# A change to a kernel

A Trainium2 kernel in raw Bass. Each change is traced through the code before it is run; then its result is given, and at the end why.

## The inputs

From the reference program:

~~~python
kernel_name = 'mk_xattn_ffn_d1_seqx_r4_7d4b97'
~~~

The reference program's inputs, by name, type and shape:

~~~text
x: float32 [4, 1024, 256]
ctx_1024: float32 [4, 77, 256]
mask_BxS2_bk0: bool [4, 77]
L0_xattn_Wq: float32 [256, 256]
L0_xattn_bq: float32 [256]
L0_xattn_Wk: float32 [256, 256]
L0_xattn_bk: float32 [256]
L0_xattn_Wv: float32 [256, 256]
L0_xattn_bv: float32 [256]
L0_xattn_Wo: float32 [256, 256]
L0_xattn_bo: float32 [256]
L0_ffn_Wr: float32 [256, 8]
L0_ffn_W1: float32 [8, 256, 1024]
L0_ffn_W2: float32 [8, 1024, 256]
~~~

## The kernel

This version passes the check below. Parts that the changes do not touch are left out, as marked.

~~~python
from contextlib import ExitStack
import numpy as np
import concourse.bass as bass
from concourse import mybir
from concourse.alu_op_type import AluOpType as ALU
F32 = mybir.dt.float32
BF16 = mybir.dt.bfloat16
I32 = mybir.dt.int32
U8 = mybir.dt.uint8
ACT = mybir.ActivationFunctionType
AX = mybir.AxisListType
P = 128
B, S, D = 4, 1024, 256
H = 16
DH = D // H
SK = 77
E, FF = 8, 1024
TOK = B * S
CAP = int(1.25 * TOK / E)
KD = D // P
HH = H // KD
HQ = HH // 2
TPG = 4
GT = TPG * P
NG = TOK // GT
GPB = S // GT
CH = -(-HH * SK // P)
PAD = (CH * P - HH * SK)
FC = FF // P
SC = CAP // P
CW = CAP // 2
ROW = D + 4
MEAN, RSTD, GATE, TOKEN = D, D + 1, D + 2, D + 3
EPS = 1e-5
MASKED = -3.0e38
FAR = 65536.0
GPI = 2
def wait(eng, sem, value):
    if isinstance(value, int) and value <= 0:
        return
    eng.wait_ge(sem, value)
class Stage:
    def __init__(self, pair, parity):
        self.pair, self.parity = pair, parity
    def count(self, per, more=0):
        if isinstance(self.pair, int):
            return per * (GPI * self.pair + self.parity) + more
        return self.pair * (GPI * per) + (per * self.parity + more)
    def turns(self, per, more=0):
        return self.pair * per + more
def pipeline(eng, step):
    def at(g):
        return Stage(g // GPI, g % GPI) if 0 <= g < NG else None
    def peeled(g):
        step(at(g + 1), at(g), at(g - 1), at(g - 2))
    for g in range(-1, GPI):
        peeled(g)
    with eng.Fori(1, NG // GPI - 1) as pair:
        for par in range(GPI):
            stages = []
            for lag in (-1, 0, 1, 2):
                q = (par - lag) % GPI
                stages.append(Stage(pair + (par - lag - q) // GPI, q))
            step(*stages)
    for g in range(NG - GPI, NG + 2):
        peeled(g)
def experts(eng, step):
    step(Stage(0, 0), Stage(0, 1))
    step(Stage(0, 1), Stage(1, 0))
    with eng.Fori(1, E // GPI - 1) as pair:
        step(Stage(pair, 0), Stage(pair, 1))
        step(Stage(pair, 1), Stage(pair + 1, 0))
    step(Stage(E // GPI - 1, 0), Stage(E // GPI - 1, 1))
    step(Stage(E // GPI - 1, 1), None)
def xattn_moe(nc, x, ctxT, mask, wqT, bq, wkT, bk, wvT, bv, woT, bo, wr, w1, w2, out):
    ctx = ExitStack()
    with ctx:
        def sb(name, shape, dt=F32):
            return ctx.enter_context(nc.sbuf_tensor(name, shape, dt))
        def sem(name):
            return ctx.enter_context(nc.semaphore(name))
        slots_dram = nc.dram_tensor("slot_rows", (E * CAP, ROW), F32, kind="Internal").ap()
        ident = sb("ident", [P, P])
        before = sb("before", [P, P], BF16)
        ones = sb("ones", [P, P], BF16)
        headmask = sb("headmask", [P, HH])
        zeros = sb("zeros", [P, ROW])
        token_no = sb("token_no", [P, TOK // P])
        rank = sb("rank", [P, TPG, E])
        neg_half = sb("neg_half", [P, TPG])
# ... lines 91 to 101 left out
        mask_row = sb("mask_row", [P, B, HQ * SK], BF16)
        x_sb = sb("x_sb", [P, TOK // P, D])
        kT = sb("kT", [P, KD, B * SK])
        kblk_mem = sb("kblk_mem", [P, B * KD * HH * SK])
# ... lines 106 to 135 left out
        onehot = sb("onehot", [P, TPG, E], BF16)
        taken = sb("taken", [P, E], BF16)
        group_taken = sb("group_taken", [P, E])
        posm = sb("posm", [P, TPG, E])
# ... lines 140 to 145 left out
        slotf = sb("slotf", [P, TPG])
        slot = [sb(f"slot{i}", [P, TPG], I32) for i in range(GPI)]
        drop, drs, scale_b, shift_b = (sb(f"base_{i}", [P, TPG]) for i in range(4))
        kblk = kblk_mem[:, :].rearrange("p (b m h k) -> p b m h k", b=B, m=KD, h=HH)
        kflat = kblk_mem[:, :].rearrange("p (b m c) -> p b m c", b=B, m=KD)
        vblk = vblk_mem[:, :].rearrange("p (b c n) -> p b c n", b=B, c=KD * CH)
        probsT = [t[:, :].rearrange("p (c n) -> p c n", c=KD * CH) for t in probsT_mem]
        w_mem = [vblk_mem, kblk_mem]
        w1_sb = [m[:, 0:KD * FF].rearrange("p (k f) -> p k f", k=KD) for m in w_mem]
        w2_sb = [m[:, KD * FF:KD * FF + FC * D].rearrange("p (c d) -> p c d", c=FC) for m in w_mem]
        hidden = probsT_mem[0][:, 0:FC * CAP].rearrange("p (c s) -> p c s", c=FC)
        spare = probsT_mem[1]
        t_slots = spare[:, 0:SC * D].rearrange("p (s d) -> p s d", s=SC)
        tT_slots = spare[:, SC * D:2 * SC * D].rearrange("p (k s) -> p k s", k=KD)
        y_sb = [spare[:, (2 + i) * SC * D:(3 + i) * SC * D].rearrange("p (s d) -> p s d", s=SC) for i in range(GPI)]
        x_flat = x_sb[:, :, :].rearrange("p t d -> p (t d)")
        srow = [x_flat[:, i * SC * ROW:(i + 1) * SC * ROW].rearrange("p (s r) -> p s r", s=SC) for i in range(GPI)]
        empty = sb("empty", [P, SC])
        dest = [sb(f"dest{i}", [P, SC], I32) for i in range(GPI)]
        sc_ps = ctx.enter_context(nc.psum_tensor("sc_ps", [P, 4, 512], F32))
        pt = [ctx.enter_context(nc.psum_tensor(f"pt{i}", [P, 512], F32)) for i in range(2)]
        wk = [ctx.enter_context(nc.psum_tensor(f"wk{i}", [P, 512], F32)) for i in range(2)]
        scores = sc_ps[:, :, 0:HQ * SK].rearrange("p q (h k) -> p q h k", h=HQ)
        kv_loaded = sem("kv_loaded")
        w_attn_loaded = sem("w_attn_loaded")
        x_loaded = [sem(f"x_loaded{i}") for i in range(GPI)]
        v_placed = sem("v_placed")
        slots_zeroed = sem("slots_zeroed")
        rows_free = sem("rows_free")
        rows_sent = [sem(f"rows_sent{i}") for i in range(GPI)]
        base_stored = sem("base_stored")
        w_loaded = [sem(f"w_loaded{i}") for i in range(GPI)]
        srow_loaded = [sem(f"srow_loaded{i}") for i in range(GPI)]
        y_sent = [sem(f"y_sent{i}") for i in range(GPI)]
        consts_set = sem("consts_set")
        consts_cut = sem("consts_cut")
# ... lines 182 to 212 left out
        proj_ps = sem("proj_ps")
        x1_ready = sem("x1_ready")
        bn2_done = sem("bn2_done")
        moments2 = sem("moments2")
# ... lines 217 to 219 left out
        tT_ready = sem("tT_ready")
        lgT_ps = sem("lgT_ps")
        lgT_ready = sem("lgT_ready")
        logits_ps = sem("logits_ps")
        choice_step = sem("choice_step")
        lsh_ready = sem("lsh_ready")
        lexp_ready = sem("lexp_ready")
        onehot_ready = sem("onehot_ready")
        taken_ready = sem("taken_ready")
        prefix_ps = sem("prefix_ps")
        posm_ready = sem("posm_ready")
        place_step = sem("place_step")
        route_ready = sem("route_ready")
        base_step = sem("base_step")
        base_ready = sem("base_ready")
        t_slots_ready = sem("t_slots_ready")
        empty_ready = sem("empty_ready")
        dest_ready = sem("dest_ready")
        tT_slots_ps = sem("tT_slots_ps")
        tT_slots_ready = sem("tT_slots_ready")
        hidden_ps = sem("hidden_ps")
        hidden_ready = [sem(f"hidden_ready{i}") for i in range(2)]
        y_ps = sem("y_ps")
        y_ready = sem("y_ready")
        x_tiles = x.rearrange("b s d -> (b s) d").rearrange("(t p) d -> p t d", p=P)
        out_rows = out.rearrange("b s d -> (b s) d")
        out_tiles = out_rows.rearrange("(t p) d -> p t d", p=P)
        V_PARTS = KD * (HH + sum(1 for h in range(HH) if h * SK // P != ((h + 1) * SK - 1) // P))
        ATTN_W_LOADS = 5
        KV_LOADS = 6
        def group(s, j=0, n=TPG):
            if isinstance(s.pair, int):
                t = TPG * (GPI * s.pair + s.parity) + j
                return slice(t, t + n)
            return bass.ds(s.pair * (GPI * TPG) + (TPG * s.parity + j), n)
        block = ctx.enter_context(nc.Block())
        waits_passed = sem("waits_passed")
        def wait_alone(eng, sem, value):
            wait(eng, sem, value)
            if not isinstance(value, int):
                eng.sem_inc(waits_passed, 1)
        @block.sync
        def _(sp):
            def load_x(s):
                wait(sp, x_loaded[s.parity], s.turns(16))
                sp.dma_start(x_sb[:, group(s), :], x_tiles[:, group(s), :]).then_inc(x_loaded[s.parity], 16)
            sp.sem_inc(base_stored, 16)
            load_x(Stage(0, 0))
            sp.dma_start(wq_sb[:, :, :], wqT.rearrange("(k p) n -> p k n", p=P)).then_inc(w_attn_loaded, 16)
            sp.dma_start(bq_sb[:, :], bq[:, :]).then_inc(w_attn_loaded, 16)
            load_x(Stage(0, 1))
# ... lines 271 to 273 left out
            sp.dma_start(wr_sb[:, :, 0:E], wr.rearrange("(k p) e -> p k e", p=P)).then_inc(w_attn_loaded, 16)
            with sp.Fori(1, NG // GPI) as pair:
                for par in range(GPI):
                    load_x(Stage(pair, par))
            sp.wait_ge(v_nat_ready, B // 2)
            sp.wait_ge(vblk_zeroed, 1)
# ... lines 280 to 290 left out
            sp.dma_start(slots_dram.rearrange("(p s) r -> p s r", p=P),
                         zeros[:, None, :].broadcast_to([P, E * CAP // P, ROW])).then_inc(slots_zeroed, 16)
            def load_weights(e, number):
                sp.dma_start(w1_sb[e.parity], w1[number].rearrange("e (k p) f -> p (e k) f", p=P)).then_inc(w_loaded[e.parity], 16)
                sp.dma_start(w2_sb[e.parity], w2[number].rearrange("e (c p) d -> p (e c) d", p=P)).then_inc(w_loaded[e.parity], 16)
            def step(nxt, cur, prev, old):
                if old:
                    wait(sp, base_ready, old.count(1, 2))
                    sp.dma_start(out_tiles[:, group(old), :], base[:, :, :]).then_inc(base_stored, 16)
            pipeline(sp, step)
            sp.wait_ge(v_now_ready, B)
            load_weights(Stage(0, 0), slice(0, 1))
            sp.wait_ge(scores_ready, TOK // P)
            load_weights(Stage(0, 1), slice(1, 2))
            def load_slots(e):
                if isinstance(e.pair, int):
                    n = (GPI * e.pair + e.parity) * CAP
                    src = slots_dram[n:n + CAP, :]
                else:
                    src = slots_dram[bass.ds(e.pair * (GPI * CAP) + e.parity * CAP, CAP), :]
                wait(sp, y_ready, e.count(SC, -SC))
                sp.dma_start(srow[e.parity], src.rearrange("(s p) r -> p s r", p=P)).then_inc(srow_loaded[e.parity], 16)
            for par in range(GPI):
                sp.wait_ge(rows_sent[par], 16 * TOK // P // GPI)
            for par in range(GPI):
                load_slots(Stage(0, par))
            with sp.Fori(1, E // GPI) as pair:
                for par in range(GPI):
                    e = Stage(pair, par)
                    load_slots(e)
                    wait(sp, y_ps, e.count(SC, -SC))
                    load_weights(e, bass.ds(pair * GPI + par, 1))
            sp.wait_ge(base_stored, 16 * (NG + 1))
        @block.gpsimd
        def _(pool):
# ... lines 326 to 332 left out
            pool.memset(headmask[:, :], 1.0)
            pool.memset(taken[:, :], 0.0).then_inc(taken_ready, 1)
            pool.memset(neg_half[:, :], -0.5)
            for q in probs:
# ... lines 337 to 350 left out
            pool.affine_select(out=headmask[:, :], in_=headmask[:, :], compare_op=ALU.is_ge, fill=0.0,
                               base=DH - 1, pattern=[[DH, HH]], channel_multiplier=-1).then_inc(consts_cut, 1)
            def inverse_std(s, var, moments, y, yy, result, step, steps, mv):
                def then(k, ins):
                    ins.then_inc(step, 1)
                    (wait_alone if k == 4 else wait)(pool, step, s.count(steps, k))
                wait_alone(pool, moments, s.count(1, 1))
                then(1, pool.tensor_scalar(var[:, :], mv[:, :, 1], EPS, None, ALU.add))
                then(2, pool.tensor_tensor(y[:, :], var[:, :], neg_half[:, :], ALU.pow))
                then(3, pool.tensor_tensor(yy[:, :], y[:, :], y[:, :], ALU.mult))
                then(4, pool.tensor_tensor(yy[:, :], yy[:, :], var[:, :], ALU.mult))
                then(5, pool.tensor_scalar(yy[:, :], yy[:, :], -0.5, 1.5, ALU.mult, ALU.add))
                return pool.tensor_tensor(result, y[:, :], yy[:, :], ALU.mult)
            def rstd_first(s):
                wait(pool, xn_ready, s.count(1))
                inverse_std(s, var1, moments1, y1, yy1, rstd1[:, :], rstd1_step, 5, mv1).then_inc(rstd1_ready, 1)
            def spread_rsum(s):
                wait(pool, rsum_ready, s.count(1, 1))
                wait_alone(pool, rsumT_ps, s.count(KD))
                pool.tensor_copy(rsum_wide[:, :, :].rearrange("p t (h d) -> p t h d", h=H),
                                 rsum[:, :, :, None].broadcast_to([P, TPG, H, DH])).then_inc(rsum_wide_ready, 1)
            def add_output_bias(s):
                wait(pool, xn_ready, s.count(1, 1))
                pool.tensor_tensor(x_sb[:, group(s), :], x_sb[:, group(s), :],
                                   bo_sb[:, None, :].broadcast_to([P, TPG, D]), ALU.add).then_inc(xb_ready, 1)
            def second_norm(s):
                r = rows[s.parity]
# ... lines 378 to 387 left out
            def rows_without_expert(s):
                r = rows[s.parity]
                wait_alone(pool, base_stored, s.count(16, 16))
                pool.tensor_scalar(drop[:, :], keep[:, :], -1.0, 1.0, ALU.mult, ALU.add).then_inc(base_step, 1)
                pool.wait_ge(base_step, s.count(3, 1))
                pool.tensor_tensor(drs[:, :], drop[:, :], r[:, :, RSTD], ALU.mult).then_inc(base_step, 1)
                wait_alone(pool, base_step, s.count(3, 2))
                pool.tensor_scalar(scale_b[:, :], drs[:, :], 1.0, None, ALU.add)
                pool.tensor_tensor(shift_b[:, :], drs[:, :], r[:, :, MEAN], ALU.mult).then_inc(base_step, 1)
                wait_alone(pool, base_step, s.count(3, 3))
                for j in range(TPG):
# ... lines 399 to 401 left out
            def dispatch(s):
                wait_alone(pool, route_ready, s.count(1, 1))
                for j in range(TPG):
                    pool.indirect_dma_start(slots_dram, bass.IndirectOffsetOnAxis(ap=slot[s.parity][:, j:j + 1], axis=0),
                                            rows[s.parity][:, j, :], None, bounds_check=E * CAP - 1,
                                            oob_is_err=False).then_inc(rows_sent[s.parity], 16)
            def step(nxt, cur, prev, old):
                if prev and old is None:
                    pool.wait_ge(slots_zeroed, 16)
                if prev:
                    spread_rsum(prev)
                if nxt:
                    rstd_first(nxt)
                if cur is None and nxt:
                    for b in range(B):
                        for m in range(KD):
                            if b == 0 and m == 0:
                                pool.wait_ge(kT_ready, KD)
                            pool.tensor_tensor(
                                kblk[:, b, m, :, :],
                                kT[:, m, b * SK:(b + 1) * SK][:, None, :].broadcast_to([P, HH, SK]),
                                headmask[:, :][:, :, None].broadcast_to([P, HH, SK]), ALU.mult).then_inc(kblk_ready, 1)
                    pool.memset(vblk_mem[:, :], 0.0).then_inc(vblk_zeroed, 1)
                    pool.wait_ge(w_attn_loaded, 16 * ATTN_W_LOADS)
                if nxt:
                    add_output_bias(nxt)
                if prev:
                    second_norm(prev)
                if old:
                    dispatch(old)
                    rows_without_expert(old)
                    wait(pool, rows_sent[old.parity], old.turns(16 * TPG, 16 * TPG))
                    pool.sem_inc(rows_free, 1)
            pipeline(pool, step)
            pool.wait_ge(base_stored, 16 * (NG + 1))
            def send_rows(e, following):
                for c in range(SC):
                    if c == 0:
                        wait(pool, dest_ready, e.count(1, 1))
                    wait_alone(pool, y_ready, e.count(SC, c + 1))
                    pool.indirect_dma_start(out_rows, bass.IndirectOffsetOnAxis(ap=dest[e.parity][:, c:c + 1], axis=0),
                                            y_sb[e.parity][:, c, :], None, bounds_check=TOK - 1,
                                            oob_is_err=False).then_inc(y_sent[e.parity], 16)
            experts(pool, send_rows)
            for par in range(GPI):
                pool.wait_ge(y_sent[par], 16 * SC * E // GPI)
        @block.scalar
        def _(act):
            act.dma_start(ctx_sb[:, :, :], ctxT.rearrange("(k p) n -> p k n", p=P)).then_inc(kv_loaded, 16)
            act.dma_start(wk_sb[:, :, :], wkT.rearrange("(k p) n -> p k n", p=P)).then_inc(kv_loaded, 16)
            act.dma_start(bk_sb[:, :], bk[:, :]).then_inc(kv_loaded, 16)
            act.dma_start(wv_sb[:, :, :], wvT.rearrange("(k p) n -> p k n", p=P)).then_inc(kv_loaded, 16)
            act.dma_start(bv_sb[:, :], bv.rearrange("(a n) -> a n", a=1).broadcast_to([P, D])).then_inc(kv_loaded, 16)
            act.dma_start(mask_u8[:, :], mask.rearrange("(a b) k -> a (b k)", a=1)).then_inc(kv_loaded, 16)
            act.wait_ge(w_attn_loaded, 16 * ATTN_W_LOADS)
            def copy_xnT(s):
                for e in range(KD):
                    wait(act, xnT_ps, s.count(KD, e + 1))
                    act.copy(xnT[:, e, :], wk[e][:, :]).then_inc(xnT_ready, 1)
            def bias_queries(s):
                for m in range(KD):
                    wait(act, q_ps, s.count(KD, m + 1))
                    act.activation(qT[s.parity][:, m, :], wk[m][:, :], ACT.Identity,
                                   bias=bq_sb[:, m:m + 1]).then_inc(q_ready, 1)
            def exponentials(s, j):
                wait(act, shifted, s.count(TPG, j + 1))
                act.activation(probs[j % 2][:, 0:H * SK], probs[j % 2][:, 0:H * SK], ACT.Exp).then_inc(probs_ready, 1)
            def copy_probsT(s, j):
                for r, (c0, n) in enumerate(((0, 4), (4, 4), (8, 2))):
                    wait(act, probsT_ps, s.count(3 * TPG, 3 * j + r + 1))
                    act.copy(probsT[s.parity][:, c0:c0 + n, j * P:(j + 1) * P],
                             pt[r % 2][:, 0:n * P].rearrange("p (c q) -> p c q", c=n)).then_inc(probsT_ready, 1)
            def copy_attn(s, m):
                wait(act, attn_ps, s.count(KD, m + 1))
                wait(act, attnT_ready, s.count(KD, m - 1))
                act.copy(attnU[:, m, :], wk[0][:, :]).then_inc(attnU_ready, 1)
            def place_values(s):
                if isinstance(s.pair, int):
                    src = vblk[:, s.pair, :, :]
                else:
                    src = vblk[:, bass.ds(s.pair, 1), :, :].rearrange("p b c n -> p (b c) n")
                wait(act, v_placed, 16 * V_PARTS)
                wait(act, attn_ps, s.count(KD))
                act.copy(v_now[:, :, :], src).then_inc(v_now_ready, 1)
            def copy_tT(s):
                for k in range(KD):
                    wait(act, tT_ps, s.count(KD, k + 1))
                    act.copy(tT[:, k, :], wk[k][:, :]).then_inc(tT_ready, 1)
            def step(nxt, cur, prev, old):
                if old:
                    copy_tT(old)
                if prev:
                    copy_probsT(prev, TPG - 1)
                if cur:
                    exponentials(cur, 0)
                if prev:
                    copy_attn(prev, 0)
                if old:
                    wait(act, lgT_ps, old.count(1, 1))
                    act.copy(lgT[:, :], wk[1][:, :]).then_inc(lgT_ready, 1)
                if cur:
                    copy_probsT(cur, 0)
                    exponentials(cur, 1)
                if prev:
                    copy_attn(prev, 1)
                if old:
                    wait(act, lsh_ready, old.count(1, 1))
                    act.activation(lexp[:, :, :], lsh[:, :, :], ACT.Exp).then_inc(lexp_ready, 1)
                if cur:
                    copy_probsT(cur, 1)
                    exponentials(cur, 2)
                if nxt:
                    copy_xnT(nxt)
                if cur:
                    copy_probsT(cur, 2)
                    exponentials(cur, 3)
                if nxt:
                    bias_queries(nxt)
                if cur and cur.parity == 0:
                    place_values(cur)
            pipeline(act, step)
            def copy_tT_slots(e):
                wait(act, tT_slots_ps, e.count(3, 1))
                act.copy(tT_slots[:, 0, 0:4 * P], pt[0][:, :]).then_inc(tT_slots_ready, 1)
                wait(act, tT_slots_ps, e.count(3, 2))
                act.copy(tT_slots[:, 1, 0:4 * P], pt[1][:, :]).then_inc(tT_slots_ready, 1)
                wait(act, tT_slots_ps, e.count(3, 3))
                act.copy(tT_slots[:, :, 4 * P:5 * P],
                         pt[0][:, 0:KD * P].rearrange("p (k s) -> p k s", k=KD)).then_inc(tT_slots_ready, 1)
            copy_tT_slots(Stage(0, 0))
            def hidden_window(e, following):
                for f in range(FC):
                    wait(act, hidden_ps, e.count(2 * FC, 2 * f + 1))
                    act.activation(hidden[:, f, 0:CW], sc_ps[:, (2 * f) % 4, 0:CW], ACT.Relu).then_inc(hidden_ready[0], 1)
                if following:
                    copy_tT_slots(following)
            experts(act, hidden_window)
        @block.vector
        def _(dve):
            dve.wait_ge(kv_loaded, 16 * KV_LOADS)
            dve.wait_ge(consts_set, 2)
            dve.tensor_scalar(mask_row[0:1, :, :].rearrange("p b (h k) -> p b h k", h=HQ),
                              mask_u8[:, :].rearrange("p (b k) -> p b k", b=B)[:, :, None, :].broadcast_to([1, B, HQ, SK]),
                              MASKED, None, ALU.mult).then_inc(mask_ready, 1)
            for m in range(KD):
                dve.wait_ge(kT_ps, m + 1)
                dve.tensor_scalar(kT[:, m, :], wk[m][:, 0:B * SK], bk_sb[:, m:m + 1], float(DH) ** -0.5,
                                  ALU.add, ALU.mult).then_inc(kT_ready, 1)
            for i in range(B // 2):
                dve.wait_ge(v_ps, i + 1)
                dve.tensor_tensor(v_nat[:, 2 * i:2 * i + 2, :], pt[i][0:SK, :].rearrange("p (b n) -> p b n", b=2),
                                  bv_sb[0:SK, None, :].broadcast_to([SK, 2, D]), ALU.add).then_inc(v_nat_ready, 1)
            def first_moments(s):
                wait(dve, x_loaded[s.parity], s.turns(16, 16))
                wait(dve, moments1, s.count(1))
                for j in range(TPG):
                    last = dve.bn_stats(bn1[:, j, :], x_sb[:, group(s, j, 1), :].rearrange("p a d -> p (a d)"))
                last.then_inc(bn1_done, 1)
                wait_alone(dve, bn1_done, s.count(1, 1))
                for j in range(TPG):
                    last = dve.bn_aggr(mv1[:, j, :], bn1[:, j, :])
                last.then_inc(moments1, 1)
            def first_norm(s):
                wait(dve, rstd1_ready, s.count(1, 1))
                wait(dve, xnT_ps, s.count(KD))
                for j in range(TPG):
                    last = dve.tensor_scalar(xn[:, j:j + 1, :], x_sb[:, group(s, j, 1), :], mv1[:, j, 0:1], rstd1[:, j:j + 1],
                                             ALU.subtract, ALU.mult)
                last.then_inc(xn_ready, 1)
            def shift_scores(s, j):
                m = rowmax[:, j % 2, :]
                wait(dve, scores_ready, s.count(TPG, j + 1))
                dve.tensor_reduce(m, scores, AX.X, ALU.max).then_inc(rowmax_ready, 1)
                wait(dve, rowmax_ready, s.count(TPG, j + 1))
                wait(dve, probsT_ps, s.count(3 * TPG, 3 * (j - 1)))
                dve.tensor_tensor(probs[j % 2][:, 0:H * SK].rearrange("p (q h k) -> p q h k", q=4, h=HQ), scores,
                                  m.rearrange("p (q h) -> p q h", q=4)[:, :, :, None].broadcast_to([P, 4, HQ, SK]),
                                  ALU.subtract).then_inc(shifted, 1)
            def sum_probs(s, j):
                wait(dve, probs_ready, s.count(TPG, j + 1))
                if j == 0:
                    wait(dve, rsum_ready, s.count(1))
                dve.tensor_reduce(sums[:, j, :], probs[j % 2][:, 0:H * SK].rearrange("p (h k) -> p h k", h=H),
                                  AX.X, ALU.add).then_inc(sums_ready, 1)
            def invert_sums(s):
                wait(dve, sums_ready, s.count(TPG, TPG))
                wait(dve, rsum_wide_ready, s.count(1))
                dve.reciprocal(rsum[:, :, :], sums[:, :, :]).then_inc(rsum_ready, 1)
            def normalise_attn(s, m):
                wait(dve, attnU_ready, s.count(KD, m + 1))
                wait(dve, rsumT_ps, s.count(KD, m + 1))
                wait(dve, proj_ps, s.count(2))
                dve.tensor_tensor(attnT[:, m, :], attnU[:, m, :], pt[1 - m][:, :], ALU.mult).then_inc(attnT_ready, 1)
            def add_residual(s):
                r = rows[s.parity]
                wait(dve, xb_ready, s.count(1, 1))
                wait(dve, rows_free, s.count(1, 1))
                for h in range(2):
                    wait(dve, proj_ps, s.count(2, h + 1))
                    dve.tensor_tensor(r[:, 2 * h:2 * h + 2, 0:D], wk[h][:, :].rearrange("p (t d) -> p t d", t=2),
                                      x_sb[:, group(s, 2 * h, 2), :], ALU.add).then_inc(x1_ready, 1)
            def second_moments(s):
                r = rows[s.parity]
                wait(dve, x1_ready, s.count(2, 2))
                wait(dve, t_ready, s.count(1))
                for j in range(TPG):
                    last = dve.bn_stats(bn2[:, j, :], r[:, j, 0:D])
                last.then_inc(bn2_done, 1)
                wait_alone(dve, bn2_done, s.count(1, 1))
                for j in range(TPG):
                    last = dve.bn_aggr(mv2[:, j, :], bn2[:, j, :])
                last.then_inc(moments2, 1)
            def choose(s):
                def then(k, ins):
                    ins.then_inc(choice_step, 1)
                    dve.wait_ge(choice_step, s.count(3, k))
# ... lines 618 to 627 left out
            def place(s):
                def then(k, ins):
                    ins.then_inc(place_step, 1)
                    dve.wait_ge(place_step, s.count(3, k))
                r = rows[s.parity]
                wait(dve, prefix_ps, s.count(1, 1))
                dve.tensor_tensor(posm[:, :, :], wk[1][:, 0:TPG * E].rearrange("p (t e) -> p t e", t=TPG),
                                  onehot[:, :, :], ALU.mult).then_inc(posm_ready, 1)
                dve.tensor_reduce(group_taken[:, :], onehot[:, :, :].rearrange("p t e -> p e t"), AX.X, ALU.add)
                wait(dve, lexp_ready, s.count(1, 1))
                dve.tensor_reduce(esum[:, :], lexp[:, :, :], AX.X, ALU.add)
                wait(dve, base_ready, s.count(1, 1))
                then(1, dve.tensor_scalar(first[:, :], cmax[:, :], float(-CAP), float(E * CAP), ALU.mult, ALU.add))
                dve.tensor_tensor(taken[:, :], taken[:, :], group_taken[:, :], ALU.add).then_inc(taken_ready, 1)
                dve.reciprocal(pmax[:, :], esum[:, :])
                then(2, dve.tensor_reduce(pos[:, :], posm[:, :, :], AX.X, ALU.add))
# ... lines 644 to 649 left out
            def step(nxt, cur, prev, old):
                if cur:
                    shift_scores(cur, 0)
                if prev:
                    sum_probs(prev, TPG - 1)
                    invert_sums(prev)
                if nxt:
                    first_moments(nxt)
                if cur:
                    shift_scores(cur, 1)
                    sum_probs(cur, 0)
                if prev:
                    normalise_attn(prev, 0)
                if old:
                    choose(old)
                if prev:
                    normalise_attn(prev, 1)
                if nxt:
                    first_norm(nxt)
                if cur:
                    shift_scores(cur, 2)
                    sum_probs(cur, 1)
                if old:
                    place(old)
                if prev:
                    add_residual(prev)
                    second_moments(prev)
                if cur:
                    shift_scores(cur, 3)
                    sum_probs(cur, 2)
            pipeline(dve, step)
            def normalise_slots(e):
                r = srow[e.parity]
                wait(dve, srow_loaded[e.parity], e.turns(16, 16))
                wait(dve, tT_slots_ps, e.count(3))
                for c in range(SC):
                    last = dve.tensor_scalar(t_slots[:, c, :], r[:, c, 0:D], r[:, c, MEAN:MEAN + 1], r[:, c, RSTD:RSTD + 1],
                                             ALU.subtract, ALU.mult)
                last.then_inc(t_slots_ready, 1)
                wait(dve, y_sent[e.parity], e.turns(16 * SC))
                wait(dve, dest_ready, e.count(1))
                dve.tensor_scalar(empty[:, :], r[:, :, TOKEN], 0.0, FAR, ALU.is_equal, ALU.mult).then_inc(empty_ready, 1)
                dve.wait_ge(empty_ready, e.count(1, 1))
                dve.scalar_tensor_tensor(dest[e.parity][:, :], r[:, :, TOKEN], -1.0, empty[:, :],
                                         ALU.add, ALU.add).then_inc(dest_ready, 1)
            normalise_slots(Stage(0, 0))
            def expert_step(e, following):
                for f in range(FC):
                    if following and f == FC // 2:
                        normalise_slots(following)
                    wait(dve, hidden_ps, e.count(2 * FC, 2 * f + 2))
                    dve.tensor_scalar(hidden[:, f, CW:CAP], sc_ps[:, (2 * f + 1) % 4, 0:CW], 0.0, None,
                                      ALU.max).then_inc(hidden_ready[1], 1)
                for c in range(SC):
                    wait(dve, y_ps, e.count(SC, c + 1))
                    dve.scalar_tensor_tensor(y_sb[e.parity][:, c, :], wk[(SC * e.parity + c) % 2][:, 0:D],
                                             srow[e.parity][:, c, GATE:GATE + 1], srow[e.parity][:, c, 0:D],
                                             ALU.mult, ALU.add).then_inc(y_ready, 1)
            experts(dve, expert_step)
        @block.tensor
        def _(pe):
            pe.wait_ge(kv_loaded, 16 * KV_LOADS)
            for m in range(KD):
                for k in range(KD):
                    last = pe.matmul(wk[m][:, 0:B * SK], wk_sb[:, k, m * P:(m + 1) * P], ctx_sb[:, k, :],
                                     start=(k == 0), stop=(k == KD - 1))
                last.then_inc(kT_ps, 1)
            for b in range(B):
                for k in range(KD):
                    last = pe.matmul(pt[b // 2][0:SK, (b % 2) * D:(b % 2 + 1) * D], ctx_sb[:, k, b * SK:(b + 1) * SK],
                                     wv_sb[:, k, :], start=(k == 0), stop=(k == KD - 1))
                if b % 2:
                    last.then_inc(v_ps, 1)
# ... lines 723 to 727 left out
            def transpose_xn(s):
                wait(pe, xn_ready, s.count(1, 1))
                wait(pe, x1_ready, s.count(2, -2))
                wait(pe, q_ready, s.count(KD))
                for k in range(KD):
                    for j in range(TPG):
                        last = pe.transpose(wk[k][:, j * P:(j + 1) * P], xn[:, j, k * P:(k + 1) * P], ident[:, :])
                    last.then_inc(xnT_ps, 1)
            def queries(s):
                wait(pe, xnT_ready, s.count(KD, KD))
                for m in range(KD):
                    for k in range(KD):
                        last = pe.matmul(wk[m][:, :], wq_sb[:, k, m * P:(m + 1) * P], xnT[:, k, :],
                                         start=(k == 0), stop=(k == KD - 1))
                    last.then_inc(q_ps, 1)
# ... lines 743 to 757 left out
            def transpose_probs(s, j):
                wait(pe, probs_ready, s.count(TPG, j + 1))
                if j == 1:
                    wait(pe, attnT_ready, s.count(KD))
                for r, (c0, n) in enumerate(((0, 4), (4, 4), (8, 2))):
                    wait(pe, probsT_ready, s.count(3 * TPG, 3 * j + (1 if r == 2 else 0)))
                    for i in range(n):
                        m, c = (c0 + i) // CH, (c0 + i) % CH
                        at = m * HH * SK + c * P
                        last = pe.transpose(pt[r % 2][:, i * P:(i + 1) * P], probs[j % 2][:, at:at + P], ident[:, :])
                    last.then_inc(probsT_ps, 1)
            def transpose_rsum(s, running):
                wait(pe, rsum_wide_ready, s.count(1, 1))
                wait(pe, probsT_ready, s.count(3 * TPG, 3 * TPG + (3 if running else 0)))
                for m in range(KD):
                    for j in range(TPG):
                        last = pe.transpose(pt[1 - m][:, j * P:(j + 1) * P], rsum_wide[:, j, m * P:(m + 1) * P], ident[:, :])
                    last.then_inc(rsumT_ps, 1)
# ... lines 776 to 786 left out
            def project(s):
                wait(pe, attnT_ready, s.count(KD, KD))
                for h in range(2):
                    if h == 1:
                        wait(pe, posm_ready, s.count(1))
                    for j in range(2):
                        for m in range(KD):
                            last = pe.matmul(wk[h][:, j * D:(j + 1) * D], attnT[:, m, (2 * h + j) * P:(2 * h + j + 1) * P],
                                             wo_sb[:, m, :], start=(m == 0), stop=(m == KD - 1))
                    last.then_inc(proj_ps, 1)
            def transpose_t(s, ahead):
                wait(pe, t_ready, s.count(1, 1))
                wait(pe, q_ready, s.count(KD, KD + ahead * KD))
                for k in range(KD):
                    for j in range(TPG):
                        last = pe.transpose(wk[k][:, j * P:(j + 1) * P], t_sb[:, j, k * P:(k + 1) * P], ident[:, :])
                    last.then_inc(tT_ps, 1)
            def router_logits(s):
                wait(pe, tT_ready, s.count(KD, KD))
                for k in range(KD):
                    last = pe.matmul(wk[1][:, :], wr_sb[:, k, :], tT[:, k, :], start=(k == 0), stop=(k == KD - 1))
                last.then_inc(lgT_ps, 1)
            def transpose_logits(s):
                wait(pe, lgT_ready, s.count(1, 1))
                for j in range(TPG):
                    last = pe.transpose(wk[1][:, j * P:(j + 1) * P], lgT[:, j * P:(j + 1) * P], ident[:, :])
                last.then_inc(logits_ps, 1)
            def count_before(s):
                wait(pe, onehot_ready, s.count(1, 1))
                wait(pe, taken_ready, s.count(1, 1))
                dst = wk[1][:, 0:TPG * E]
                pe.matmul(dst, before[:, :], onehot[:, :, :], start=True, stop=False)
# ... lines 819 to 825 left out
            def step(nxt, cur, prev, old):
                if cur:
                    if cur.parity == 0:
                        wait(pe, kblk_ready, cur.turns(KD, KD))
                    score(cur, 0)
                if old:
                    transpose_t(old, 2 if cur else 1 if prev else 0)
                if prev:
                    transpose_probs(prev, TPG - 1)
                    weigh_values(prev, 0)
                if old:
                    router_logits(old)
                if cur:
                    score(cur, 1)
                    transpose_probs(cur, 0)
                if old:
                    transpose_logits(old)
                if prev:
                    transpose_rsum(prev, cur is not None)
                    weigh_values(prev, 1)
                if cur:
                    score(cur, 2)
                if old:
                    count_before(old)
                if cur:
                    transpose_probs(cur, 1)
                if prev:
                    project(prev)
                if cur:
                    score(cur, 3)
                if nxt:
                    transpose_xn(nxt)
                if cur:
                    transpose_probs(cur, 2)
                if nxt:
                    queries(nxt)
            pipeline(pe, step)
            def transpose_slots(e):
                wait(pe, t_slots_ready, e.count(1, 1))
                wait(pe, tT_slots_ready, e.count(3))
                for k in range(KD):
                    for c in range(4):
                        last = pe.transpose(pt[k][:, c * P:(c + 1) * P], t_slots[:, c, k * P:(k + 1) * P], ident[:, :])
                    last.then_inc(tT_slots_ps, 1)
                wait(pe, tT_slots_ready, e.count(3, 1))
                for k in range(KD):
                    last = pe.transpose(pt[0][:, k * P:(k + 1) * P], t_slots[:, 4, k * P:(k + 1) * P], ident[:, :])
                last.then_inc(tT_slots_ps, 1)
            transpose_slots(Stage(0, 0))
            def expert_step(e, following):
                wait(pe, w_loaded[e.parity], e.turns(32, 32))
                wait(pe, tT_slots_ready, e.count(3, 3))
                for f in range(FC):
                    for w in range(2):
                        wait(pe, hidden_ready[w], e.count(FC, f - 1))
                        for k in range(KD):
                            last = pe.matmul(sc_ps[:, (2 * f + w) % 4, 0:CW], w1_sb[e.parity][:, k, f * P:(f + 1) * P],
                                             tT_slots[:, k, w * CW:(w + 1) * CW], start=(k == 0), stop=(k == KD - 1))
                        last.then_inc(hidden_ps, 1)
                if following:
                    transpose_slots(following)
                for w in range(2):
                    wait(pe, hidden_ready[w], e.count(FC, FC))
                for c in range(SC):
                    wait(pe, y_ready, e.count(SC, c - 1))
                    for f in range(FC):
                        last = pe.matmul(wk[(SC * e.parity + c) % 2][:, 0:D], hidden[:, f, c * P:(c + 1) * P],
                                         w2_sb[e.parity][:, f, :], start=(f == 0), stop=(f == FC - 1))
                    last.then_inc(y_ps, 1)
            experts(pe, expert_step)
def kernel(x, ctx_1024, mask_BxS2_bk0, L0_xattn_Wq, L0_xattn_bq, L0_xattn_Wk, L0_xattn_bk, L0_xattn_Wv, L0_xattn_bv,
           L0_xattn_Wo, L0_xattn_bo, L0_ffn_Wr, L0_ffn_W1, L0_ffn_W2):
    import concourse.bacc as bacc
    from concourse.bass_utils import run_bass_kernel_spmd
    arrays = {
        "in_x": np.asarray(x),
        "in_ctxT": np.asarray(ctx_1024).reshape(B * SK, D).T,
        "in_mask": np.asarray(mask_BxS2_bk0),
        "in_wqT": np.asarray(L0_xattn_Wq).T, "in_bq": np.asarray(L0_xattn_bq).reshape(KD, P).T,
        "in_wkT": np.asarray(L0_xattn_Wk).T, "in_bk": np.asarray(L0_xattn_bk).reshape(KD, P).T,
        "in_wvT": np.asarray(L0_xattn_Wv).T, "in_bv": np.asarray(L0_xattn_bv),
        "in_woT": np.asarray(L0_xattn_Wo).T, "in_bo": np.asarray(L0_xattn_bo),
        "in_wr": np.asarray(L0_ffn_Wr), "in_w1": np.asarray(L0_ffn_W1), "in_w2": np.asarray(L0_ffn_W2),
    }
    arrays = {name: np.ascontiguousarray(a) for name, a in arrays.items()}
    nc = bacc.Bacc("TRN2", target_bir_lowering=False, num_devices=1)
    args = [nc.dram_tensor(name, a.shape, mybir.dt.from_np(a.dtype), kind="ExternalInput").ap() for name, a in arrays.items()]
    args.append(nc.dram_tensor("out_x", (B, S, D), F32, kind="ExternalOutput").ap())
    xattn_moe(nc, *args)
    r = run_bass_kernel_spmd(nc, [arrays], core_ids=[0])
    return r.results[0]["out_x"]
~~~

## The check

Each version is built for the chip and then run in the instruction-level simulator with its race detector on. The run must end, and the outputs must be finite and agree with the reference within bounds. A version can fail by a data race, a semaphore race, a deadlock, NaN or inf, wrong values, a read of memory that it has not written, or a refusal by the build. The simulator fills memory that was never written with NaN and refuses most reads of bytes that still belong to an earlier tile. The race detector takes semaphore waits and drains, with what follows from them, as order. Queue order serves between TensorE's matmuls and transposes, except in the row-tile case below; on another engine it does not order a compute instruction's write after an earlier compute instruction's read, whatever the distance. It also counts as data races, when nothing orders them, two engines on one PSUM bank and 32-partition quadrant, reads included; two matmuls from different row tiles of one tiling mode into one bank and quadrant; and two Pool instructions in which different Q7 cores both read or both write the same 16 partitions, the cores being counted from each operand's start partition. A wait on an engine's compute instruction covers its earlier compute instructions. Most reads of SBUF or PSUM bytes last written under another tensor's name are refused, padding included.

## Change 1, to the kernel above

~~~diff
--- before.py
+++ after.py
@@ -28,7 +28,8 @@
 PAD = (CH * P - HH * SK)
 FC = FF // P
 SC = CAP // P
-CW = CAP // 2
+MIN_TILES = 2
+BANK = 512
 ROW = D + 4
 MEAN, RSTD, GATE, TOKEN = D, D + 1, D + 2, D + 3
 EPS = 1e-5
@@ -72,6 +73,8 @@
         step(Stage(pair, 1), Stage(pair + 1, 0))
     step(Stage(E // GPI - 1, 0), Stage(E // GPI - 1, 1))
     step(Stage(E // GPI - 1, 1), None)
+def skipped_too(c, tiles):
+    return 1 if c < tiles - 1 else SC - tiles + 1
 def xattn_moe(nc, x, ctxT, mask, wqT, bq, wkT, bk, wvT, bv, woT, bo, wr, w1, w2, out):
     ctx = ExitStack()
     with ctx:
@@ -161,6 +164,8 @@
         x_flat = x_sb[:, :, :].rearrange("p t d -> p (t d)")
         srow = [x_flat[:, i * SC * ROW:(i + 1) * SC * ROW].rearrange("p (s r) -> p s r", s=SC) for i in range(GPI)]
         empty = sb("empty", [P, SC])
+        tiles_f = [sb(f"tiles_f{i}", [P, E]) for i in range(2)]
+        tiles_used = sb("tiles_used", [P, E], I32)
         dest = [sb(f"dest{i}", [P, SC], I32) for i in range(GPI)]
         sc_ps = ctx.enter_context(nc.psum_tensor("sc_ps", [P, 4, 512], F32))
         pt = [ctx.enter_context(nc.psum_tensor(f"pt{i}", [P, 512], F32)) for i in range(2)]
@@ -232,6 +237,9 @@
         route_ready = sem("route_ready")
         base_step = sem("base_step")
         base_ready = sem("base_ready")
+        totals_ps = sem("totals_ps")
+        tiles_step = sem("tiles_step")
+        tiles_ready = sem("tiles_ready")
         t_slots_ready = sem("t_slots_ready")
         empty_ready = sem("empty_ready")
         dest_ready = sem("dest_ready")
@@ -252,6 +260,16 @@
                 t = TPG * (GPI * s.pair + s.parity) + j
                 return slice(t, t + n)
             return bass.ds(s.pair * (GPI * TPG) + (TPG * s.parity + j), n)
+        def by_tiles(eng, e, body):
+            if isinstance(e.pair, int):
+                n = GPI * e.pair + e.parity
+                cell = tiles_used[0:1, n:n + 1]
+            else:
+                cell = tiles_used[0:1, bass.ds(e.pair * GPI + e.parity, 1)]
+            used = eng.value_load(cell, min_val=MIN_TILES, max_val=SC)
+            for tiles in range(MIN_TILES, SC + 1):
+                with eng.If(used == tiles):
+                    body(tiles)
         block = ctx.enter_context(nc.Block())
         waits_passed = sem("waits_passed")
         def wait_alone(eng, sem, value):
@@ -434,14 +452,19 @@
                     pool.sem_inc(rows_free, 1)
             pipeline(pool, step)
             pool.wait_ge(base_stored, 16 * (NG + 1))
+            pool.wait_ge(tiles_ready, 1)
             def send_rows(e, following):
-                for c in range(SC):
-                    if c == 0:
-                        wait(pool, dest_ready, e.count(1, 1))
-                    wait_alone(pool, y_ready, e.count(SC, c + 1))
-                    pool.indirect_dma_start(out_rows, bass.IndirectOffsetOnAxis(ap=dest[e.parity][:, c:c + 1], axis=0),
-                                            y_sb[e.parity][:, c, :], None, bounds_check=TOK - 1,
-                                            oob_is_err=False).then_inc(y_sent[e.parity], 16)
+                def send(tiles):
+                    for c in range(tiles):
+                        if c == 0:
+                            wait(pool, dest_ready, e.count(1, 1))
+                        wait_alone(pool, y_ready, e.count(SC, c + 1))
+                        pool.indirect_dma_start(out_rows, bass.IndirectOffsetOnAxis(ap=dest[e.parity][:, c:c + 1], axis=0),
+                                                y_sb[e.parity][:, c, :], None, bounds_check=TOK - 1,
+                                                oob_is_err=False).then_inc(y_sent[e.parity], 16)
+                    if tiles < SC:
+                        pool.sem_inc(y_sent[e.parity], 16 * (SC - tiles))
+                by_tiles(pool, e, send)
             experts(pool, send_rows)
             for par in range(GPI):
                 pool.wait_ge(y_sent[par], 16 * SC * E // GPI)
@@ -529,13 +552,18 @@
                 act.copy(tT_slots[:, :, 4 * P:5 * P],
                          pt[0][:, 0:KD * P].rearrange("p (k s) -> p k s", k=KD)).then_inc(tT_slots_ready, 1)
             copy_tT_slots(Stage(0, 0))
-            def hidden_window(e, following):
-                for f in range(FC):
-                    wait(act, hidden_ps, e.count(2 * FC, 2 * f + 1))
-                    act.activation(hidden[:, f, 0:CW], sc_ps[:, (2 * f) % 4, 0:CW], ACT.Relu).then_inc(hidden_ready[0], 1)
+            act.wait_ge(tiles_ready, 1)
+            def hidden_half(e, following):
+                def first_half(tiles):
+                    half = tiles * P // 2
+                    for f in range(FC):
+                        wait(act, hidden_ps, e.count(2 * FC, 2 * f + 1))
+                        act.activation(hidden[:, f, 0:half], sc_ps[:, (2 * f) % 4, 0:half],
+                                       ACT.Relu).then_inc(hidden_ready[0], 1)
+                by_tiles(act, e, first_half)
                 if following:
                     copy_tT_slots(following)
-            experts(act, hidden_window)
+            experts(act, hidden_half)
         @block.vector
         def _(dve):
             dve.wait_ge(kv_loaded, 16 * KV_LOADS)
@@ -692,19 +720,38 @@
                 dve.wait_ge(empty_ready, e.count(1, 1))
                 dve.scalar_tensor_tensor(dest[e.parity][:, :], r[:, :, TOKEN], -1.0, empty[:, :],
                                          ALU.add, ALU.add).then_inc(dest_ready, 1)
+            dve.wait_ge(totals_ps, 1)
+            tiles_before = None
+            for i, full in enumerate(range(MIN_TILES, SC)):
+                result = tiles_used if full == SC - 1 else tiles_f[i % 2]
+                if i == 0:
+                    last = dve.tensor_scalar(result[:, :], wk[0][:, 0:E], float(full * P), float(MIN_TILES), ALU.is_gt, ALU.add)
+                else:
+                    dve.wait_ge(tiles_step, i)
+                    last = dve.scalar_tensor_tensor(result[:, :], wk[0][:, 0:E], float(full * P), tiles_before[:, :],
+                                                    ALU.is_gt, ALU.add)
+                last.then_inc(tiles_ready if full == SC - 1 else tiles_step, 1)
+                tiles_before = result
+            dve.wait_ge(tiles_ready, 1)
             normalise_slots(Stage(0, 0))
             def expert_step(e, following):
-                for f in range(FC):
-                    if following and f == FC // 2:
-                        normalise_slots(following)
-                    wait(dve, hidden_ps, e.count(2 * FC, 2 * f + 2))
-                    dve.tensor_scalar(hidden[:, f, CW:CAP], sc_ps[:, (2 * f + 1) % 4, 0:CW], 0.0, None,
-                                      ALU.max).then_inc(hidden_ready[1], 1)
-                for c in range(SC):
-                    wait(dve, y_ps, e.count(SC, c + 1))
-                    dve.scalar_tensor_tensor(y_sb[e.parity][:, c, :], wk[(SC * e.parity + c) % 2][:, 0:D],
-                                             srow[e.parity][:, c, GATE:GATE + 1], srow[e.parity][:, c, 0:D],
-                                             ALU.mult, ALU.add).then_inc(y_ready, 1)
+                def second_half(tiles):
+                    half = tiles * P // 2
+                    for f in range(FC):
+                        if following and f == FC // 2:
+                            normalise_slots(following)
+                        wait(dve, hidden_ps, e.count(2 * FC, 2 * f + 2))
+                        if 2 * half > BANK:
+                            src = sc_ps[:, (2 * f + 1) % 4, 0:half]
+                        else:
+                            src = sc_ps[:, (2 * f) % 4, half:2 * half]
+                        dve.tensor_scalar(hidden[:, f, half:2 * half], src, 0.0, None, ALU.max).then_inc(hidden_ready[1], 1)
+                    for c in range(tiles):
+                        wait(dve, y_ps, e.count(SC, c + 1))
+                        dve.scalar_tensor_tensor(y_sb[e.parity][:, c, :], wk[(SC * e.parity + c) % 2][:, 0:D],
+                                                 srow[e.parity][:, c, GATE:GATE + 1], srow[e.parity][:, c, 0:D],
+                                                 ALU.mult, ALU.add).then_inc(y_ready, skipped_too(c, tiles))
+                by_tiles(dve, e, second_half)
             experts(dve, expert_step)
         @block.tensor
         def _(pe):
@@ -871,27 +918,37 @@
                 for k in range(KD):
                     last = pe.transpose(pt[0][:, k * P:(k + 1) * P], t_slots[:, 4, k * P:(k + 1) * P], ident[:, :])
                 last.then_inc(tT_slots_ps, 1)
+            pe.wait_ge(taken_ready, NG + 1)
+            pe.wait_ge(x1_ready, 2 * NG)
+            pe.matmul(wk[0][:, 0:E], ones[:, :], taken[:, :], start=True, stop=True).then_inc(totals_ps, 1)
             transpose_slots(Stage(0, 0))
+            pe.wait_ge(tiles_ready, 1)
             def expert_step(e, following):
+                def products(tiles):
+                    width = tiles * P
+                    windows = 2 if width > BANK else 1
+                    for f in range(FC):
+                        for w in range(windows):
+                            for half in (range(2) if windows == 1 else (w,)):
+                                wait(pe, hidden_ready[half], e.count(FC, f - 1))
+                            n = width // windows
+                            for k in range(KD):
+                                last = pe.matmul(sc_ps[:, (2 * f + w) % 4, 0:n], w1_sb[e.parity][:, k, f * P:(f + 1) * P],
+                                                 tT_slots[:, k, w * n:(w + 1) * n], start=(k == 0), stop=(k == KD - 1))
+                            last.then_inc(hidden_ps, 2 // windows)
+                    if following:
+                        transpose_slots(following)
+                    for half in range(2):
+                        wait(pe, hidden_ready[half], e.count(FC, FC))
+                    for c in range(tiles):
+                        wait(pe, y_ready, e.count(SC, c - 1))
+                        for f in range(FC):
+                            last = pe.matmul(wk[(SC * e.parity + c) % 2][:, 0:D], hidden[:, f, c * P:(c + 1) * P],
+                                             w2_sb[e.parity][:, f, :], start=(f == 0), stop=(f == FC - 1))
+                        last.then_inc(y_ps, skipped_too(c, tiles))
                 wait(pe, w_loaded[e.parity], e.turns(32, 32))
                 wait(pe, tT_slots_ready, e.count(3, 3))
-                for f in range(FC):
-                    for w in range(2):
-                        wait(pe, hidden_ready[w], e.count(FC, f - 1))
-                        for k in range(KD):
-                            last = pe.matmul(sc_ps[:, (2 * f + w) % 4, 0:CW], w1_sb[e.parity][:, k, f * P:(f + 1) * P],
-                                             tT_slots[:, k, w * CW:(w + 1) * CW], start=(k == 0), stop=(k == KD - 1))
-                        last.then_inc(hidden_ps, 1)
-                if following:
-                    transpose_slots(following)
-                for w in range(2):
-                    wait(pe, hidden_ready[w], e.count(FC, FC))
-                for c in range(SC):
-                    wait(pe, y_ready, e.count(SC, c - 1))
-                    for f in range(FC):
-                        last = pe.matmul(wk[(SC * e.parity + c) % 2][:, 0:D], hidden[:, f, c * P:(c + 1) * P],
-                                         w2_sb[e.parity][:, f, :], start=(f == 0), stop=(f == FC - 1))
-                    last.then_inc(y_ps, 1)
+                by_tiles(pe, e, products)
             experts(pe, expert_step)
 def kernel(x, ctx_1024, mask_BxS2_bk0, L0_xattn_Wq, L0_xattn_bq, L0_xattn_Wk, L0_xattn_bk, L0_xattn_Wv, L0_xattn_bv,
            L0_xattn_Wo, L0_xattn_bo, L0_ffn_Wr, L0_ffn_W1, L0_ffn_W2):
~~~

### Trace

1. Hunks in order. Constants: TOK=4096, CAP=640, SC=5, FC=8, NG=8, E=8.
 - `CW` is replaced by `MIN_TILES = 2` and `BANK = 512`.
 - `skipped_too(c, tiles)` gives the increment for the last tile.
 - New SBUF tensors `tiles_f[0..1]` (fp32 [128,8]) and `tiles_used` (int32).
 - New semaphores `totals_ps`, `tiles_step`, `tiles_ready`.
 - `by_tiles`: a `value_load` of `tiles_used[0:1, n]`, then one `If` per tiles in 2..5.
 - Pool: waits on `tiles_ready`, sends `tiles` rows of `y_sb`, makes up `y_sent` by `sem_inc`.
 - ACT: Relu over `sc_ps[:, (2f)%4, 0:half]` into `hidden[:, f, 0:half]`.
 - DVE: builds `tiles_used` from `wk[0][:, 0:E]`; the max reads one of two banks by `2 * half > BANK`; `y_ready` uses `skipped_too`.
 - PE: a totals matmul into `wk[0][:, 0:E]`; one or two windows; `hidden_ps` incremented by `2 // windows`; `y_ps` uses `skipped_too`.

2. Is the totals matmul ordered and legal? `taken_ready` gets 1 from the memset and 1 per group in `place`, so `pe.wait_ge(taken_ready, NG + 1)` = 9 covers the last add to `taken`. `ones` and `taken` are both bf16; the output is fp32 in PSUM with `start=True`. The readers of `wk[0]` before it: `add_residual` is covered by `x1_ready >= 16`; `copy_tT` of group 7 is covered by `router_logits` waiting on `tT_ready` at count(KD, KD); `copy_attn` of group 7 precedes that `copy_tT` on ACT and is covered with it. The write of `ones` and the bodies of `count_before`, `choose` and `place` lie partly in lines left out. Per partition `taken` is at most 32, exact in bf16. The printed waits close this write.

3. The tile count. The loop runs full = 2, 3, 4. For i=0, `tiles_f[0]` = (total > 256) + 2, incrementing `tiles_step` to 1. For i=1, after `tiles_step >= 1`, `tiles_f[1]` = (total > 384) + `tiles_f[0]`, to 2. For i=2, after `tiles_step >= 2`, `tiles_used` = (total > 512) + `tiles_f[1]`, incrementing `tiles_ready`. The range is 2..5. Each instruction has one PSUM tensor input, and all start at partition 0. All four engines wait on `tiles_ready >= 1` before `value_load`. PE's later writes to `wk[0]` come after that wait, so the DVE reads are done.

4. Which tile counts occur? The 8 totals sum to 4096. All 8 experts take tiles=5 only if each total exceeds 512, which needs a sum of at least 8×513 = 4104. So at least one expert has a total of 512 or less, tiles ≤ 4, width ≤ 512 and `windows = 1`. The single-window branch runs on any input.

5. Semaphore totals per expert. `hidden_ps`: 8×2 in either mode = 16 = 2·FC. `hidden_ready[0]` and `[1]`: 8 each. `y_ps` and `y_ready` for tiles=4: increments 1, 1, 1, 2 = 5; for tiles=2: 1, 4 = 5; for tiles=5: five ones. `y_sent`: 16·tiles + 16·(5 − tiles) = 80. The DVE wait `y_ps >= 5e + c + 1` for c=3, tiles=4 asks for 5e+4; the value jumps from 5e+3 to 5e+5 on that tile's own matmul, the only increment that can meet it. No count falls short, so no deadlock arises here.

6. The branch tiles=5: half=320, `2 * half` = 640 > 512. PE writes banks (2f)%4 and (2f+1)%4 with n=320; ACT reads the even bank, DVE the odd one. The waits are `hidden_ps >= 16e+2f+1` and `16e+2f+2`, each met by its own matmul. The engines stay on different banks.

7. The branch tiles=4, first trip f=0: width=512, n=512. PE writes `sc_ps[:, 0, 0:512]` and increments `hidden_ps` by 2, from 16e to 16e+2. ACT waits for `e.count(2 * FC, 2 * f + 1)` = 16e+1 and reads `sc_ps[:, 0, 0:256]`. DVE waits for 16e+2 and reads `src = sc_ps[:, (2 * f) % 4, half:2 * half]` = `sc_ps[:, 0, 256:512]`. `sc_ps` is [128, 4, 512] fp32, so index 0 is one 2 KiB bank, and both reads span all four quadrants.

 Is either read ordered after the other? One increment releases both. ACT's only wait in the loop is on `hidden_ps`. DVE's only wait before the max is on `hidden_ps`. Neither waits on the other's `hidden_ready`. Through PE, the f=0 matmul waits for `hidden_ready[half] >= 8e − 1`, which concerns the previous expert. Nothing orders the two reads.

 The Trainium skill, PSUM — Partial Sum Buffer, states that a ScalarE read and a VectorE read on one bank and quadrant collide even at disjoint columns, and that the guard is by bank, not by address. The check counts the same pair as a data race, reads included.

8. Middle and last trips. At f=3 the bank is 6%4 = 2: PE first waits for both `hidden_ready >= 8e+2`, so the f=1 readers of bank 2 are finished, and then ACT reads columns 0:256 and DVE 256:512 of bank 2 on the same increment to 16e+8. At f=4 `normalise_slots(following)` delays DVE, but its waits (`srow_loaded`, `tT_slots_ps`, `y_sent`, `dest_ready`, `empty_ready`) do not follow from ACT's f=4 activation of this expert. At f=7, bank 14%4 = 2, the pair repeats. For tiles=3 (half=192) and tiles=2 (half=128) the pattern is the same. The conflict occurs on every trip of such an expert.

9. Bank reuse between modes. After a five-tile expert, f=0 of a four-tile expert writes bank 0, and the earlier `wait(pe, hidden_ready[half], e.count(FC, FC))` on both halves has already covered all reads of the previous expert. That reuse is closed.

10. `wk` alternation with skipped tiles. With tiles=4 and parity 0, c=3 uses `wk[1]`; the next expert at c=0 uses `wk[(5+0)%2]` = `wk[1]` again. PE waits for `y_ready >= 5(e+1) − 1` = 5e+4, which is reached only by the jump from 5e+3 to 5e+5 on the c=3 read. The reuse is covered. At c=1 it writes `wk[0]` after `y_ready >= 5(e+1)`, also covered.

11. Pool's make-up increment. `pool.sem_inc(y_sent[e.parity], 16 * (SC - tiles))` runs on the sequencer while the DMAs may be in flight. The DVE waits for the full `e.turns(16 * SC)` = 80·pair, which needs every DMA increment as well. The next increments on that parity follow `dest_ready`, which DVE raises after this wait. The full value has one meaning. It also comes at the end of an expert whose hidden stage has already passed through step 7.

12. Unwritten data. The y matmuls read `hidden[:, f, 0:tiles·128]`, all written by the two halves. Pool sends only `y_sb[:, c]` for c < tiles. Skipped slots hold no token, since slots fill from 0 up to the total. The SBUF growth is under 100 bytes per partition. On how the builder treats `value_load`, `If` and an increment of 2 or 4 on a compute instruction, the Trainium skill does not say beyond its general line that compute semaphores go by 1; a refusal remains possible but is not shown by the printed lines.

13. Weighing. The counts, the totals path and the `wk` reuse close. The fault of steps 7 and 8 is certain: some expert must run with one window, and there ACT and DVE read one PSUM bank and quadrant with no order between them. A build refusal would come earlier but rests on unknown behaviour, and the `y_sent` increment comes later and closes. The forecast is a data race, a PSUM bank conflict on `sc_ps` between the ACT Relu and the DVE max, at f=0 of the first expert with at most 512 tokens.

Verdict before the run: it fails with a data race (chance of passing: 4 in 100).

### Result

The version failed with a data race.

~~~text
PsumBankConflict: PSUM bank conflict (core 0): Activation READ(sc_ps) and the earlier DVE READ(sc_ps) both use PSUM bank 0, partitions 0-31, and nothing orders them: the earlier instruction is DVE instruction #456 and engine Activation is only synchronized with DVE instructions through #453.
Prior Instruction I-3529 : DVE TensorScalarPtr wait:S[hidden_ps]>=2 out=[dt.float32@probsT0_set+128:[[5120, 128], [1, 128]]] in=[dt.float32@sc_ps_set+128:[[2048, 128], [1, 128]], 0] op0=AluOpType.max reverse0=False op1=AluOpType.bypass reverse1=False apply_transpose=False is_tensor_scalar_addr=False is_scalar_tensor_tensor=False is_tensor_tensor_scan=False negate_second_output=False  update:S[hidden_ready1]++1
Current Instruction I-1948 : ACT Activation wait:S[hidden_ps]>=1 out=[dt.float32@probsT0_set:[[5120, 128], [1, 128]]] in=[dt.float32@sc_ps_set:[[2048, 128], [1, 128]], 0, 1, 0] func=ActivationFunctionType.Relu  update:S[hidden_ready0]++1
~~~

## Trying a fix

Step 7 found this: I-3529 (DVE, `hidden_ps>=2`) and I-1948 (Activation, `hidden_ps>=1`) both read bank 0 of `sc_ps`; offset 128 fixes `tiles` at 2. A repair must order the reads; a DVE wait on `hidden_ready[0]` does so and keeps the single window.

~~~diff
--- before.py
+++ after.py
@@ -745,4 +745,5 @@
                             src = sc_ps[:, (2 * f + 1) % 4, 0:half]
                         else:
+                            wait(dve, hidden_ready[0], e.count(FC, f + 1))
                             src = sc_ps[:, (2 * f) % 4, half:2 * half]
                         dve.tensor_scalar(hidden[:, f, half:2 * half], src, 0.0, None, ALU.max).then_inc(hidden_ready[1], 1)
~~~

DVE reads the shared bank only after ACT's read of the same `f`; PE refills it only after both halves, and the next trip uses the other bank. ACT waits only on PE for this trip, so no cycle forms. Uncounted increments of `hidden_ready[0]` follow the counted ones on ACT. The remaining risk is a later fault in the branches or skipped-tile counts that the early stop hid, which is judged small. Chance of passing: 85 in 100.

The patched version stopped with an error in the simulator.

~~~text
RuntimeError: Attempt to update semaphore #114 y_sent0 but it's being used by a software dma
~~~

### A second try, on top of the first

The first try's patch stands: its bank conflict no longer shows, and the fault it hid does. The simulator refuses an update of `y_sent0`, a semaphore of Pool's indirect DMAs. The change's `pool.sem_inc(y_sent[e.parity], 16 * (SC - tiles))` makes that update; with `tiles` at 2 it adds 48 after two sends of 16. Step 11 checked counts only. DVE and the end of Pool need 80 per expert, so all of it must come from DMAs. Five sends supply it: an empty slot's `TOKEN` is 0, its `dest` is FAR - 1 = 65535, above `TOK - 1`, so skipped tiles write no row. A separate semaphore would leave `y_sent` thresholds dependent on data. Only the Pool lines go back; `base_stored` and `rows_free` are not used by Pool's DMAs.

~~~diff
--- before.py
+++ after.py
@@ -453,17 +453,12 @@
             pipeline(pool, step)
             pool.wait_ge(base_stored, 16 * (NG + 1))
-            pool.wait_ge(tiles_ready, 1)
             def send_rows(e, following):
-                def send(tiles):
-                    for c in range(tiles):
-                        if c == 0:
-                            wait(pool, dest_ready, e.count(1, 1))
-                        wait_alone(pool, y_ready, e.count(SC, c + 1))
-                        pool.indirect_dma_start(out_rows, bass.IndirectOffsetOnAxis(ap=dest[e.parity][:, c:c + 1], axis=0),
-                                                y_sb[e.parity][:, c, :], None, bounds_check=TOK - 1,
-                                                oob_is_err=False).then_inc(y_sent[e.parity], 16)
-                    if tiles < SC:
-                        pool.sem_inc(y_sent[e.parity], 16 * (SC - tiles))
-                by_tiles(pool, e, send)
+                for c in range(SC):
+                    if c == 0:
+                        wait(pool, dest_ready, e.count(1, 1))
+                    wait_alone(pool, y_ready, e.count(SC, c + 1))
+                    pool.indirect_dma_start(out_rows, bass.IndirectOffsetOnAxis(ap=dest[e.parity][:, c:c + 1], axis=0),
+                                            y_sb[e.parity][:, c, :], None, bounds_check=TOK - 1,
+                                            oob_is_err=False).then_inc(y_sent[e.parity], 16)
             experts(pool, send_rows)
             for par in range(GPI):
~~~

Every increment of `y_sent` now comes from a DMA, 80 per expert. The jump of `y_ready` to 5e+5 meets Pool's waits for skipped tiles. Their `y_sb` source is stale but written: attention filled `probsT_mem[1]`, and the bounds check drops the rows. The new reads end before DVE's next writes through `y_sent`. The remaining risk is another fault in later experts, dynamic branches or loops, not yet reached. Chance of passing: 84 in 100.

The patched version passed the check.

The run confirms that both reported faults are gone; the patched version was not run on a chip. The DVE wait orders the two reads that share a bank, so the patch cures the conflict and keeps the single window, giving up the overlap of those reads. The first try says that a repair must order the reads; reading different banks, as the two-window branch does, would have removed the conflict as well. Pool again issues five sends per expert, so that part of the change is lost. That skipped tiles write no row rests on left-out lines that fill `TOKEN`.

## Why change 1 failed

The rule comes from the Trainium skill, PSUM — Partial Sum Buffer: ScalarE and VectorE may not use one bank and quadrant unordered, even for reads of disjoint columns. In the kernel before the change, ACT read bank `(2 * f) % 4` and DVE bank `(2 * f + 1) % 4`.

The second rule comes from the simulator's message: a semaphore that a software DMA is using takes no update from elsewhere. Before the change, each increment of `y_sent` came from one of Pool's DMAs, five per expert.

For the bank conflict a chip would be harmed too: the skill page reports error status 1004 and mostly wrong data when such reads overlap, which the shared release makes likely (not run on a chip). The refusal of the `y_sent` update is the simulator's, and no run here shows what a chip does with that update.

The trace in hindsight. Step 7 decided the first failure, with the real cause. It worked tiles=4; the run met tiles=2 at expert 0, a case step 8 named.

Steps 11 and 13 were wrong to close the `y_sent` make-up increment. Step 11 weighed the order of the increments as well as the count, which the second try overlooks, but not whether a semaphore of Pool's DMAs may be raised by `sem_inc`; the run after the first try refused it. The conflict at the first hidden trip had hidden this second fault.

Step 4's sum of 4096 rested on the left-out `choose`, and step 12's "slots fill from 0" on the left-out part of `place`. The runs settle the doubt of steps 12 and 13: the build accepted `value_load`, `If` and the larger compute increments, and the patched version passed with them.

To carry over. When a change merges two PSUM outputs into one bank, or splits one bank's evacuation by columns between ScalarE and VectorE, work out the bank index each engine reads in every branch. Two engines that share a bank and quadrant need an order between their accesses, from a wait or from what follows from other waits, even for reads of disjoint columns. When a change skips DMAs, check also who makes up their semaphore: the right total is not enough where a software DMA uses it.
